# A change to a kernel

A Trainium2 kernel in raw Bass. Each change is traced through the code before it is run; then its result is given, and at the end why.

## The inputs

From the reference program:

~~~python
kernel_name = 'mk_macaron_d1_jaxref_r8_20af90'
~~~

The reference program's inputs, by name, type and shape:

~~~text
L0_attn_x: float32 [8, 256, 128]
L0_attn_Wq: float32 [128, 128]
L0_attn_Wk: float32 [128, 128]
L0_attn_Wv: float32 [256, 128]
L0_attn_Wg: float32 [256, 128]
L0_attn_Wo: float32 [128, 256]
L0_attn_gnorm_w: float32 [64]
L0_ffn_w_red: float32 [128, 16]
L0_ffn_wg: float32 [8, 16]
L0_ffn_w1: float32 [8, 128, 512]
L0_ffn_b1: float32 [8, 512]
L0_ffn_w2: float32 [8, 512, 128]
L0_ffn_b2: float32 [8, 128]
~~~

## The kernel

This version passes the check below. Parts that the changes do not touch are left out, as marked.

~~~python
from contextlib import ExitStack
import numpy as np
import concourse.bass as bass
from concourse import mybir
F32 = mybir.dt.float32
F16 = mybir.dt.float16
I32 = mybir.dt.int32
U32 = mybir.dt.uint32
ALU = mybir.AluOpType
ACT = mybir.ActivationFunctionType
AX = mybir.AxisListType
P = 128
SEQS, T, D = 8, 256, 128
TOKENS = SEQS * T
NT = TOKENS // P
TPS = T // P
E, F, GATE = 8, 512, 16
NF = F // P
NS = (TOKENS + E * (P - 1)) // P
HEADS, DK, DV = 4, 32, 64
VD = HEADS * DV
EPS = 1e-5
ROW_SCALE = 16.0
WEIGHT_SCALE = 64.0
UNSCALE = 1.0 / (ROW_SCALE * WEIGHT_SCALE)
RSQRT_MAGIC = float(0x5F3759DF)
NEWTON_STEPS = 3
C_THRESH = 0
C_IOTA_E = C_THRESH + NT
C_IOTA_S = C_IOTA_E + E
C_BEFORE = C_IOTA_S + NS
C_TOKEN = C_BEFORE + E * E
C_COLS = C_TOKEN + NT
def rope_tables():
    inv_freq = (1.0 / np.float32(10000.0) ** (np.arange(0, DK, 2, dtype=np.float32) / np.float32(DK))).astype(np.float32)
    angle = (np.arange(T, dtype=np.float32)[:, None] * inv_freq[None, :]).astype(np.float64)
    cos = np.tile(np.cos(angle).T, (2 * HEADS, 1))
    sin = np.tile(np.concatenate([-np.sin(angle).T, np.sin(angle).T]), (HEADS, 1))
    gamma = 1.0 - 2.0 ** (-5.0 - np.arange(HEADS))
    grow = np.repeat(gamma[:, None] ** np.arange(T)[None, :], DK, axis=0)
    q_factor = grow * DK ** -0.5 * UNSCALE
    k_factor = UNSCALE / grow
    table = np.stack([cos * q_factor, cos * k_factor, sin * q_factor, sin * k_factor], axis=1)
    return np.ascontiguousarray(table.reshape(P, 4 * T).astype(np.float32))
def small_constants():
    table = np.zeros((P, C_COLS), np.float32)
    table[:, C_THRESH:C_IOTA_E] = P * np.arange(NT)
    table[:, C_IOTA_E:C_IOTA_S] = np.arange(E)
    table[:, C_IOTA_S:C_BEFORE] = np.arange(NS)
    e = np.arange(E)
    table[:, C_BEFORE:C_TOKEN] = (e[None, :] < e[:, None]).astype(np.float32).reshape(-1)
    table[:, C_TOKEN:] = P * np.arange(NT)[None, :] + np.arange(P)[:, None]
    return table
def half_constants():
    i = np.arange(P)
    tile, expert = i // E, i % E
    parts = [
        i[:, None] == i[None, :],
        i[:, None] < i[None, :],
        (expert[:, None] == expert[None, :]) & (tile[:, None] < tile[None, :]),
        np.tile(i, (P, 1)),
        np.ones((P, P)),
        expert[:, None] == np.arange(E)[None, :],
    ]
    return np.concatenate([np.asarray(p, np.float16) for p in parts], axis=1)
def causal_mask():
    i = np.arange(P)
    causal = (i[:, None] <= i[None, :]).astype(np.float32)
    return np.concatenate([np.eye(P, dtype=np.float32), causal, np.ones((P, P), np.float32), causal,
                           (i[:, None] // DV == np.arange(P // DV)[None, :]).astype(np.float32)], axis=1)
class Counter:
    def __init__(self, engine, sem, step=1):
        self.engine, self.sem, self.step, self.count = engine, sem, step, 0
    def mark(self, instruction):
        instruction.then_inc(self.sem, self.step)
        self.count += self.step
        return (self.sem, self.count)
    def wait(self, *marks):
        for m in marks:
            if m is not None:
                self.engine.wait_ge(*m)
def macaron(nc, x, w_proj, w_o, gnorm, w_redT, wg, w1, b1T, w2, b2, rope, consts, halves, masks, out):
    ctx = ExitStack()
    with ctx:
        ctx.enter_context(nc.allow_low_precision("float16 parts are exact splits"))
        def sb(name, shape, dt=F32):
            return ctx.enter_context(nc.sbuf_tensor(name, shape, dt))
        def ring(name, n, shape, dt=F32):
            return [sb(f"{name}{i}", shape, dt) for i in range(n)]
        def sem(name):
            return ctx.enter_context(nc.semaphore(name))
        def dma_counters(name, n):
            return [Counter(None, sem(f"{name}{i}"), 16) for i in range(n)]
# ... lines 94 to 97 left out
        sp = nc.sync
        banks = [ctx.enter_context(nc.psum_tensor(f"bank{i}", [P, 512], F32)) for i in range(8)]
        emptied = [None] * 8
        c32 = sb("c32", [P, C_COLS])
        c16 = sb("c16", [P, 5 * P + E], F16)
        mask_sb = sb("mask_sb", [P, 4 * P + 2])
        rope_sb = sb("rope_sb", [P, 4 * T])
        ident16, before16, tile_before16, iota16, ones16 = (c16[:, k * P:(k + 1) * P] for k in range(5))
        expert16 = c16[:, 5 * P:5 * P + E]
        ident32, score_mask, head_rows = mask_sb[:, 0:P], mask_sb[:, P:4 * P], mask_sb[:, 4 * P:]
        x_sb = sb("x_sb", [P, NT, D])
        row_stats = sb("row_stats", [P, NT, 6])
        row_mean_var = sb("row_mean_var", [P, NT, 2])
        xnT = sb("xnT", [P, 2, TOKENS], F16)
        w_proj32 = sb("w_proj32", [P, 4 * P + 2 * VD])
        w_proj16 = sb("w_proj16", [P, 2, 4 * P + 2 * VD], F16)
# ... lines 114 to 117 left out
        w_stage = sb("w_stage", [P, 2, E * F])
        w1_16 = sb("w1_16", [P, E * NF * 2 * P], F16)
        w2_16 = sb("w2_16", [P, E * NF * 2 * D], F16)
        b1_sb = sb("b1_sb", [P, E * NF])
        b2_sb = sb("b2_sb", [P, E * D])
        rows_dram = [nc.dram_tensor(f"rows{k}", [TOKENS, 2 * D], F16) for k in range(2)]
        y_dram = [nc.dram_tensor(f"y{k}", [NS * P, D], F32) for k in range(2)]
        def load(name, dst, src):
            return Counter(None, sem(f"load_{name}"), 16).mark(sp.dma_start(dst, src))
        LOADS = 2
        x_tiles = x.rearrange("(t p) d -> p t d", p=P)
        x_in = []
        for g in range(LOADS):
            n = NT // LOADS
            x_in.append(load(f"x{g}", x_sb[:, g * n:(g + 1) * n, :], x_tiles[:, g * n:(g + 1) * n, :]))
            if g == 0:
                wg_in = load("wg", wg_sb[:, :], wg)
                w_redT_in = load("w_redT", w_redT_sb[:, :], w_redT)
                masks_in = load("masks", mask_sb[:, :], masks)
                halves_in = load("halves", c16[:, :], halves)
        W_PARTS = 4
        ep = E // W_PARTS
        w1_in, w2_in = [], []
        for g in range(W_PARTS):
            cols = slice(g * ep * F, (g + 1) * ep * F)
            w1_in.append(load(f"w1_{g}", w_stage[:, 0, cols].rearrange("p (e f) -> p e f", e=ep),
                              w1[g * ep:(g + 1) * ep].rearrange("e d f -> d e f")))
        consts_in = load("consts", c32[:, :], consts)
        b1_in = load("b1", b1_sb[:, :], b1T)
        for g in range(W_PARTS):
            cols = slice(g * ep * F, (g + 1) * ep * F)
# ... lines 149 to 181 left out
        COL_GATE = NT // LOADS
        def gate_norms():
            ones = dve.mark(dve.engine.memset(rs_val[:, :], 1.0))
            dve.wait(wg_in)
            m = dve.mark(dve.engine.tensor_tensor(gate_sq[:, :], wg_sb[:, :], wg_sb[:, :], ALU.mult))
            dve.wait(m)
            m = dve.mark(dve.engine.tensor_reduce(gate_ss[:, :], gate_sq[:, :], AX.X, ALU.add))
            dve.wait(m, ones)
            return dve.mark(dve.engine.tensor_scalar(rs_val[0:E, COL_GATE:COL_GATE + 1], gate_ss[:, :], 1e-8, None, ALU.max))
        def gate_weights(rs_ready):
# ... lines 192 to 206 left out
            m = act.mark(act.engine.activation(gate_w16[:, 0, :], gate_w32[:, :], ACT.Copy))
            pool.wait(m)
            return pool.mark(pool.engine.tensor_tensor(gate_w16[:, 1, :], gate_w32[:, :], gate_w16[:, 0, :], ALU.subtract)), scaled
        def weights_hi(hi, src, loaded):
            act.wait(loaded)
            scaled = act.mark(act.engine.activation(src, src, ACT.Copy, scale=WEIGHT_SCALE))
            act.wait(scaled)
            return act.mark(act.engine.activation(hi, src, ACT.Copy))
        def weights_lo(lo, src, hi, hi_ready):
            pool.wait(hi_ready)
            return pool.mark(pool.engine.tensor_tensor(lo, src, hi, ALU.subtract))
        def expert_weights_views(w16, which, g):
            src = w_stage[:, which, g * ep * F:(g + 1) * ep * F].rearrange("p (m c) -> p m c", c=P)
            dst = w16[:, g * ep * 2 * F:(g + 1) * ep * 2 * F].rearrange("p (m h c) -> p m h c", h=2, c=P)
            return src, dst[:, :, 0, :], dst[:, :, 1, :]
        def expert_weights_hi(w16, which, g, loaded):
            src, hi, lo = expert_weights_views(w16, which, g)
            return weights_hi(hi, src, loaded)
        def expert_weights_lo(w16, which, g, hi_ready):
            src, hi, lo = expert_weights_views(w16, which, g)
            return weights_lo(lo, src, hi, hi_ready)
        def split_expert_weights(w16, which, g, loaded):
            return expert_weights_lo(w16, which, g, expert_weights_hi(w16, which, g, loaded))
        def layernorm_stats(tiles, ready):
            marks = []
            for t, m in zip(tiles, ready):
                dve.wait(m)
                marks.append(dve.mark(dve.engine.bn_stats(row_stats[:, t, :], x_sb[:, t, :])))
            for t, m in zip(tiles, marks):
                dve.wait(m)
                m = dve.mark(dve.engine.bn_aggr(row_mean_var[:, t, :], row_stats[:, t, :]))
            return m
        def layernorm_value(col, t0, n, stats_ready, val_read):
            k = ROW_SCALE ** -2
            dve.wait(stats_ready, val_read)
            return dve.mark(dve.engine.tensor_scalar(rs_val[:, col:col + n], row_mean_var[:, t0:t0 + n, 1],
                                                     k, EPS * k, ALU.mult, ALU.add))
        ROW_BUFS = SEQS
# ... lines 245 to 249 left out
        xn16_stored = [None] * ROW_BUFS
        def normalise(seq, buf, col, rs_ready):
            n32 = xn32[buf]
            dve.wait(rs_ready, xn32_read[buf])
            for j in range(TPS):
                t = TPS * seq + j
                m = dve.mark(dve.engine.tensor_scalar(n32[:, j, :], x_sb[:, t, :], row_mean_var[:, t, 0:1],
                                                      rs_out[:, col + j:col + j + 1], ALU.subtract, ALU.mult))
            return m
        def rows_hi(buf, normalised):
            act.wait(normalised, xn16_transposed[buf], xn16_stored[buf])
            return act.mark(act.engine.activation(xn16[buf][:, :, 0, :], xn32[buf][:, :, :], ACT.Copy))
        def rows_lo(buf, hi, lo_engine):
            n32, n16 = xn32[buf], xn16[buf]
            lo_engine.wait(hi)
            lo = lo_engine.mark(lo_engine.engine.tensor_tensor(n16[:, :, 1, :], n32[:, :, :], n16[:, :, 0, :], ALU.subtract))
            xn32_read[buf] = lo
            return lo
        def store_rows(k, seq, buf, split):
            sp.wait_ge(*split)
            rows = rows_dram[k].ap().rearrange("(t p) c -> p t c", p=P)[:, TPS * seq:TPS * (seq + 1), :]
            xn16_stored[buf] = rows_store[buf].mark(
                sp.dma_start(rows, xn16[buf][:, :, :, :].rearrange("p t h d -> p t (h d)")))
            return xn16_stored[buf]
        xnT_read = [None] * SEQS
        def transpose_rows(seq, buf, split, b):
            n16 = xn16[buf]
            b16 = banks[b][:, :].bitcast(F16)
# ... lines 278 to 283 left out
            xn16_transposed[buf] = m
            act.wait(m, xnT_read[seq])
            m = act.mark(act.engine.activation(xnT[:, :, seq * T:(seq + 1) * T],
                                               b16[:, 0:2 * T].rearrange("p (h t) -> p h t", h=2), ACT.Copy))
            emptied[b] = m
            return m
        logits = sb("logits", [P, NT, E])
        def gate_matmuls(seq, xT_ready, w_ready, b):
            def product(j, rows, weights, first, last):
                if j == 0 and first:
                    pe.wait(xT_ready, w_ready, emptied[b])
                t = TPS * seq + j
                m = pe.engine.matmul(banks[b][:, j * E:(j + 1) * E], xnT[:, rows, t * P:(t + 1) * P], gate_w16[:, weights, :],
                                     start=first, stop=last)
                if j == TPS - 1 and last:
                    xnT_read[seq] = pe.mark(m)
            return [lambda j=j, a=a: product(j, *a) for j in range(TPS)
                    for a in ((0, 0, True, False), (0, 1, False, False), (1, 0, False, True))]
        def gate_logits(seq, b):
            act.wait(xnT_read[seq])
            m = act.mark(act.engine.activation(logits[:, TPS * seq:TPS * (seq + 1), :],
                                               banks[b][:, 0:TPS * E].rearrange("p (t e) -> p t e", e=E),
                                               ACT.Copy, scale=UNSCALE))
            emptied[b] = m
            return m
        shape_te = [P, NT, E]
        r_max = sb("r_max", [P, NT])
        r_shift = sb("r_shift", shape_te)
        r_exp = sb("r_exp", shape_te)
        r_sum = sb("r_sum", [P, NT])
        half_score = [sb(f"half_score{k}", [P, NT]) for k in range(2)]
        r_cand = sb("r_cand", shape_te)
        r_expert = sb("r_expert", [P, NT])
        member = sb("member", shape_te, F16)
        count16 = sb("count16", [P, P], F16)
        r_rank = sb("r_rank", shape_te)
        r_total = sb("r_total", [P, E])
        r_cmp = sb("r_cmp", [P, E, NT])
        r_tiles = sb("r_tiles", [P, E])
        r_tri = sb("r_tri", [P, E, E])
        r_start = sb("r_start", [P, E])
        r_start_slot = sb("r_start_slot", [P, E])
        r_posf = sb("r_posf", [P, NT])
        slot_of = [sb(f"slot_of{k}", [P, NT], U32) for k in range(2)]
        r_posi = sb("r_posi", [P, NT], I32)
        r_rowi = sb("r_rowi", [P, NT], I32)
        r_tilei = sb("r_tilei", [P, NT], I32)
        r_rowf = sb("r_rowf", [P, NT])
        r_tilef = sb("r_tilef", [P, NT])
        row_hot = sb("row_hot", [P, NT, P], F16)
        tile_hot = sb("tile_hot", [P, NT, NS])
        tile_token = sb("tile_token", [P, NT, NS], F16)
        token_of = [sb(f"token_of{k}", [P, NS], U32) for k in range(2)]
        s_cmp = sb("s_cmp", [1, NS, E - 1])
        s_expert = sb("s_expert", [1, NS])
        offsets = [sb(f"offsets{k}", [1, 3, NS], I32) for k in range(2)]
        OFF_W, OFF_B1, OFF_B2 = range(3)
        def route(k, logits_ready):
            v = dve.engine
            def step(instruction):
                m = dve.mark(instruction)
                dve.wait(m)
                return m
            def over_experts(a):
                return a.unsqueeze(2).broadcast_to(shape_te)
            dve.wait(logits_ready, consts_in)
            step(v.tensor_reduce(r_max[:, :], logits[:, :, :], AX.X, ALU.max))
            shifted = step(v.tensor_tensor(r_shift[:, :, :], logits[:, :, :], over_experts(r_max[:, :]), ALU.subtract))
            act.wait(shifted)
            exps = act.mark(act.engine.activation(r_exp[:, :, :], r_shift[:, :, :], ACT.Exp))
            iota_e = c32[:, C_IOTA_E:C_IOTA_S].unsqueeze(1).broadcast_to(shape_te)
            step(v.tensor_scalar(r_cand[:, :, :], r_shift[:, :, :], 0.0, float(E), ALU.is_lt, ALU.mult))
            step(v.tensor_tensor(r_cand[:, :, :], r_cand[:, :, :], iota_e, ALU.add))
            step(v.tensor_reduce(r_expert[:, :], r_cand[:, :, :], AX.X, ALU.min))
            m = step(v.tensor_tensor(member[:, :, :], iota_e, over_experts(r_expert[:, :]), ALU.is_equal))
            members = member[:, :, :].rearrange("p t e -> p (t e)")
            counts, ranks, tokens = banks[0], banks[1], banks[2]
            pe.wait(m, emptied[0])
            m = pe.mark(pe.engine.matmul(counts[:, 0:P], members, ones16, start=True, stop=True))
            dve.wait(m)
            m = dve.mark(v.tensor_copy(count16[:, :], counts[:, 0:P]))
            emptied[0] = m
            pe.wait(m, emptied[1])
            pe.engine.matmul(ranks[:, P:P + E], count16[:, :], expert16, start=True, stop=True)
            pe.engine.matmul(ranks[:, 0:P], before16, members, start=True, stop=False)
            ranked = pe.mark(pe.engine.matmul(ranks[:, 0:P], count16[:, :], tile_before16, start=False, stop=True))
            dve.wait(ranked)
            step(v.tensor_copy(r_total[:, :], ranks[:, P:P + E]))
            thresholds = c32[:, C_THRESH:C_IOTA_E].unsqueeze(1).broadcast_to([P, E, NT])
            step(v.tensor_tensor(r_cmp[:, :, :], r_total[:, :].unsqueeze(2).broadcast_to([P, E, NT]), thresholds, ALU.is_gt))
            step(v.tensor_reduce(r_tiles[:, :], r_cmp[:, :, :], AX.X, ALU.add))
            before = c32[:, C_BEFORE:C_TOKEN].rearrange("p (a b) -> p a b", a=E)
            step(v.tensor_tensor(r_tri[:, :, :], r_tiles[:, :].unsqueeze(1).broadcast_to([P, E, E]), before, ALU.mult))
            started = step(v.tensor_reduce(r_start[:, :], r_tri[:, :, :], AX.X, ALU.add))
            step(v.tensor_scalar(r_start_slot[:, :], r_start[:, :], float(P), None, ALU.mult))
            m = step(v.tensor_tensor(r_rank[:, :, :], ranks[:, 0:P].rearrange("p (t e) -> p t e", e=E),
                                     r_start_slot[:, :].unsqueeze(1).broadcast_to(shape_te), ALU.add))
            emptied[1] = m
            step(v.tensor_tensor(r_rank[:, :, :], r_rank[:, :, :], member[:, :, :], ALU.mult))
            step(v.tensor_reduce(r_posf[:, :], r_rank[:, :, :], AX.X, ALU.add))
            step(v.tensor_copy(r_posi[:, :], r_posf[:, :]))
            dve.mark(v.tensor_scalar(r_rowi[:, :], r_posi[:, :], P - 1, None, ALU.bitwise_and))
            split_pos = dve.mark(v.tensor_scalar(r_tilei[:, :], r_posi[:, :], 7, None, ALU.logical_shift_right))
            iota_s = c32[0:1, C_IOTA_S:C_BEFORE].unsqueeze(2).broadcast_to([1, NS, E - 1])
            starts = r_start[0:1, 1:E].unsqueeze(1).broadcast_to([1, NS, E - 1])
            dve.wait(started)
            compared = dve.mark(v.tensor_tensor(s_cmp[:, :, :], starts, iota_s, ALU.is_le))
            dve.wait(split_pos)
            dve.mark(v.tensor_copy(r_rowf[:, :], r_rowi[:, :]))
            located = dve.mark(v.tensor_copy(r_tilef[:, :], r_tilei[:, :]))
            dve.wait(compared)
            experts_known = dve.mark(v.tensor_reduce(s_expert[:, :], s_cmp[:, :, :], AX.X, ALU.add))
            shape_ts = [P, NT, NS]
            iota_ts = c32[:, C_IOTA_S:C_BEFORE].unsqueeze(1).broadcast_to(shape_ts)
            dve.wait(located)
            hot = dve.mark(v.tensor_tensor(tile_hot[:, :, :], iota_ts, r_tilef[:, :].unsqueeze(2).broadcast_to(shape_ts), ALU.is_equal))
            dve.wait(experts_known)
            for row, unit in ((OFF_W, 2 * F), (OFF_B1, NF), (OFF_B2, D)):
                offsets_ready = dve.mark(v.tensor_scalar(offsets[k][:, row, :], s_expert[:, :], float(unit), None, ALU.mult))
            dve.wait(hot)
            dve.mark(v.tensor_tensor(tile_token[:, :, :], tile_hot[:, :, :],
                                     c32[:, C_TOKEN:C_COLS].unsqueeze(2).broadcast_to(shape_ts), ALU.mult))
            pe.wait(emptied[2])
            for t in range(NT):
                m = dve.mark(v.tensor_scalar(row_hot[:, t, :], iota16, r_rowf[:, t:t + 1], None, ALU.is_equal))
                pe.wait(m)
                m = pe.engine.matmul(tokens[:, 0:NS], row_hot[:, t, :], tile_token[:, t, :], start=(t == 0), stop=(t == NT - 1))
            m = pe.mark(m)
            slots_ready = dve.mark(v.tensor_copy(slot_of[k][:, :], r_posf[:, :]))
            dve.wait(m)
            tokens_ready = dve.mark(v.tensor_copy(token_of[k][:, :], tokens[:, 0:NS]))
            emptied[2] = tokens_ready
            dve.wait(exps)
            step(v.tensor_reduce(r_sum[:, :], r_exp[:, :, :], AX.X, ALU.add))
            step(v.reciprocal(half_score[k][:, :], r_sum[:, :]))
            scores_ready = dve.mark(v.tensor_scalar(half_score[k][:, :], half_score[k][:, :], 0.5, None, ALU.mult))
            return slots_ready, scores_ready, tokens_ready, offsets_ready
        GATHERS, SLOTS_T, HIDDEN, RESULTS = 8, 3, 3, 4
        slot_rows = ring("slot_rows", GATHERS, [P, 2, D], F16)
        gather_done = dma_counters("gathered", GATHERS)
        slotT = ring("slotT", SLOTS_T, [P, 2, P], F16)
        hidden32 = ring("hidden32_", HIDDEN, [P, NF, P])
        hidden16 = ring("hidden16_", HIDDEN, [P, 2, NF, P], F16)
        y_sb = ring("y_sb", RESULTS, [P, D])
        y_store = dma_counters("y_stored", RESULTS)
        BANK_T, BANK_UP, BANK_DOWN = (0, 1, 7), (2, 3, 4), (5, 6)
        gathered, transposed, t_copied, up_done, activated, hidden_split, down_done, y_stored = ({} for _ in range(8))
        def load_offsets(eng, k, row, limit, ready):
            regs = [eng.engine.alloc_register(f"off{k}_{row}_{i}") for i in range(NS)]
            eng.wait(ready)
            eng.engine.reg_load(regs, offsets[k][0:1, row, :])
            return [eng.engine.snap(r, min_val=0, max_val=limit) for r in regs]
        def experts(k, rows_stored, tokens_ready, offsets_ready, w1_ready, last_of_w2=None):
            s0, s1 = k * NS, (k + 1) * NS
            w_off = load_offsets(pe, k, OFF_W, (E - 1) * 2 * F, offsets_ready)
            b1_off = load_offsets(act, k, OFF_B1, (E - 1) * NF, offsets_ready)
            b2_off = load_offsets(dve, k, OFF_B2, (E - 1) * D, offsets_ready)
            pool.wait(tokens_ready, *rows_stored)
            pe.wait(w1_ready, *(emptied[b] for b in BANK_T + BANK_UP + BANK_DOWN))
            act.wait(b1_in)
            dve.wait(b2_in)
            def gather(s):
                pool.wait(transposed.get(s - GATHERS))
                gathered[s] = gather_done[s % GATHERS].mark(pool.engine.indirect_dma_start(
                    slot_rows[s % GATHERS][:, :, :].rearrange("p h d -> p (h d)"), None, rows_dram[k].ap(),
                    bass.IndirectOffsetOnAxis(token_of[k][:, s - s0:s - s0 + 1], 0)))
            def transpose(s):
                rows, t16 = slot_rows[s % GATHERS], slotT[s % SLOTS_T]
                b = BANK_T[s % len(BANK_T)]
                b16 = banks[b][:, :].bitcast(F16)
                pe.wait(gathered[s])
                pe.engine.transpose(b16[:, 0:P], rows[:, 0, :], ident16)
                transposed[s] = pe.mark(pe.engine.transpose(b16[:, P:2 * P], rows[:, 1, :], ident16))
                act.wait(transposed[s], up_done.get(s - SLOTS_T))
                t_copied[s] = act.mark(act.engine.activation(t16[:, :, :], b16[:, 0:2 * P].rearrange("p (h t) -> p h t", h=2), ACT.Copy))
                emptied[b] = t_copied[s]
# ... lines 460 to 470 left out
            def activate(s):
                h = hidden32[s % HIDDEN]
                b = BANK_UP[s % len(BANK_UP)]
                act.wait(up_done[s], hidden_split.get(s - HIDDEN))
                bias = b1_sb[:, bass.ds(b1_off[s - s0], NF)]
                for f in range(NF):
                    m = act.mark(act.engine.activation(h[:, f, :], banks[b][:, f * P:(f + 1) * P], ACT.Gelu,
                                                       bias=bias[:, f:f + 1], scale=UNSCALE))
                activated[s] = emptied[b] = m
            def split(s):
                h, parts = hidden32[s % HIDDEN], hidden16[s % HIDDEN]
                dve.wait(activated[s], down_done.get(s - HIDDEN))
                m = dve.mark(dve.engine.tensor_copy(parts[:, 0, :, :], h[:, :, :]))
                dve.wait(m)
                hidden_split[s] = dve.mark(dve.engine.tensor_tensor(parts[:, 1, :, :], h[:, :, :], parts[:, 0, :, :], ALU.subtract))
            def down(s):
                parts = hidden16[s % HIDDEN]
                b = BANK_DOWN[s % len(BANK_DOWN)]
                pe.wait(hidden_split[s])
                for f in range(NF):
                    w = w2_16[:, bass.ds(w_off[s - s0] + 2 * f * D, 2 * D)]
                    if f == 0:
                        pe.engine.matmul(banks[b][:, 0:2 * D], parts[:, 0, f, :], w, start=True, stop=False)
# ... lines 494 to 497 left out
            def finish(s):
                y = y_sb[s % RESULTS]
                b = BANK_DOWN[s % len(BANK_DOWN)]
                dve.wait(down_done[s], y_stored.get(s - RESULTS))
                m = dve.mark(dve.engine.scalar_tensor_tensor(y[:, :], banks[b][:, 0:D], 1.0 / WEIGHT_SCALE,
                                                             b2_sb[:, bass.ds(b2_off[s - s0], D)], ALU.mult, ALU.add))
                dve.wait(m)
                m = dve.mark(dve.engine.scalar_tensor_tensor(y[:, :], banks[b][:, D:2 * D], 1.0 / WEIGHT_SCALE,
                                                             y[:, :], ALU.mult, ALU.add))
                emptied[b] = m
                sp.wait_ge(*m)
                y_stored[s] = y_store[s % RESULTS].mark(sp.dma_start(y_dram[k].ap()[(s - s0) * P:(s - s0 + 1) * P, :], y[:, :]))
            T_AHEAD = SLOTS_T - 1
            for s in range(s0, s0 + GATHERS // 2):
                gather(s)
            w2_ready = last_of_w2() if last_of_w2 is not None else None
            for s in range(s0 + GATHERS // 2, s0 + GATHERS - 1):
                gather(s)
            for s in range(s0, s0 + T_AHEAD):
                transpose(s)
            for s in range(s0, s1 + 2):
                if s + GATHERS - 1 < s1:
                    gather(s + GATHERS - 1)
                if s + T_AHEAD < s1:
                    transpose(s + T_AHEAD)
                if s < s1:
                    up(s)
                    activate(s)
                if s == s0:
                    pe.wait(w2_ready)
                if s0 <= s - 2:
                    down(s - 2)
                if s0 <= s - 1 < s1:
                    split(s - 1)
                if s0 <= s - 2:
                    finish(s - 2)
            return [y_stored[s] for s in range(s1 - RESULTS, s1)]
        BACK = 6
        back = ring("back", BACK, [P, D])
        back_landed = dma_counters("back_landed", BACK)
        fetched, added_back = {}, {}
        def fetch(k, t):
            n = k * NT + t
            pool.wait(added_back.get(n - BACK))
            fetched[n] = back_landed[n % BACK].mark(pool.engine.indirect_dma_start(
                back[n % BACK][:, :], None, y_dram[k].ap(), bass.IndirectOffsetOnAxis(slot_of[k][:, t:t + 1], 0)))
        def add_back(k, t, x_ready=None):
            n = k * NT + t
            dve.wait(fetched[n], x_ready)
            added_back[n] = dve.mark(dve.engine.scalar_tensor_tensor(x_sb[:, t, :], back[n % BACK][:, :], half_score[k][:, t:t + 1],
                                                                     x_sb[:, t, :], ALU.mult, ALU.add))
            return added_back[n]
        rows_stored = []
        group = NT // LOADS
        seqs = group // TPS
        gate_value = gate_norms()
        rs_free = None
        for g in range(LOADS):
            tiles = range(g * group, (g + 1) * group)
            m = layernorm_stats(tiles, [x_in[g]] + [None] * (group - 1))
            m = layernorm_value(0, g * group, group, m, rs_free)
            dve.wait(gate_value if g == 0 else None)
            *_, rs_ready = rsqrt_steps(group + (g == 0), m, [rs_free])
            span = range(g * seqs, (g + 1) * seqs)
            hi, split, xT = {}, {}, {}
            for seq in span:
                normalised = normalise(seq, seq % ROW_BUFS, TPS * seq - g * group, rs_ready)
                hi[seq] = rows_hi(seq % ROW_BUFS, normalised)
            if g == 0:
                gate_ready, _ = gate_weights(rs_ready)
# ... lines 568 to 583 left out
        slots_ready, scores_ready, tokens_ready, offsets_ready = route(0, logits_ready)
        w2_last = expert_weights_hi(w2_16, 1, W_PARTS - 1, w2_in[W_PARTS - 1])
        proj_hi = weights_hi(w_proj16[:, 0, :], w_proj32[:, :], proj_in)
        results_stored = experts(0, rows_stored, tokens_ready, offsets_ready, w1_ready,
                                 lambda: expert_weights_lo(w2_16, 1, W_PARTS - 1, w2_last))
        proj_ready = weights_lo(w_proj16[:, 1, :], w_proj32[:, :], w_proj16[:, 0, :], proj_hi)
        pool.wait(wo_in, gnorm_in)
        wo_ready = pool.mark(pool.engine.tensor_scalar(w_o_sb[:, :, :], w_o_sb[:, :, :], gnorm_sb[:, 0:1], None, ALU.mult))
        CHUNKS = VD // P
# ... lines 593 to 600 left out
        BANK_OUT, BANK_ROWS, BANK_MIX = (0, 1), 2, 7
        BANK_QK, BANK_V, BANK_G = (3, 4), 5, 6
        BANK_SCORE = (3, 4, 5, 6)
        COL_X1, COL_X2, COL_HEAD = 0, TPS, 2 * TPS
        RS_N = COL_HEAD + TPS * HEADS
        (norm1, norm2, split1, split2, xT_ready, qk_done, rot_ready, v_ready, g_ready, scored, masked, mixed,
         squared, heads_gated, projected_out, sums_done, sums_ready, attended) = ({} for _ in range(18))
        def add_first(b):
            tiles = [TPS * b + j for j in range(TPS)]
            added, stats = {}, {}
            def add(t):
                added[t] = add_back(0, t)
            def stat(t):
                dve.wait(added[t])
                stats[t] = dve.mark(dve.engine.bn_stats(row_stats[:, t, :], x_sb[:, t, :]))
            def aggregate(t):
                dve.wait(stats[t])
                stats[t] = dve.mark(dve.engine.bn_aggr(row_mean_var[:, t, :], row_stats[:, t, :]))
# ... lines 619 to 644 left out
        def rotate(b):
            tmp, r = rot_tmp[b % 2], rotated[b % 2]
            dve.wait(rot_ready.get(b - 2))
            for j in range(2):
                dve.wait(qk_done[b, j])
                m = dve.mark(dve.engine.tensor_tensor(tmp[:, j, :], banks[BANK_QK[j]][:, :], rope_sb[:, j * 2 * T:(j + 1) * 2 * T], ALU.mult))
                emptied[BANK_QK[j]] = m
            pool.wait(m, scored.get(b - 2))
            rot_ready[b] = pool.mark(pool.engine.tensor_tensor(r[:, :], tmp[:, 0, :], tmp[:, 1, :], ALU.add))
        def run_next(queue):
            if queue:
                queue.pop(0)()
# ... lines 657 to 703 left out
        def mask(b):
            def head(h):
                dve.wait(scored[b, h], mixed.get(b - 2) if h == 0 else None)
                m = dve.mark(dve.engine.tensor_tensor(weights[b % 2][:, h, :], banks[BANK_SCORE[h]][:, 0:3 * P], score_mask, ALU.mult))
                emptied[BANK_SCORE[h]] = masked[b] = m
            return [lambda h=h: head(h) for h in range(HEADS)]
# ... lines 710 to 721 left out
        def square_heads(b):
            bank = banks[BANK_MIX]
            act.wait(mixed[b], sums_done.get(b - 1))
            squared[b] = act.mark(act.engine.activation(squaresT[:, :, :].rearrange("p c t -> p (c t)"), bank[:, :], ACT.Square))
        def gate_heads(b):
            dve.wait(squared[b], g_ready[b], projected_out.get(b - 2))
            m = dve.mark(dve.engine.tensor_tensor(gatedT[b % 2][:, :, :].rearrange("p c t -> p (c t)"), banks[BANK_MIX][:, :],
                                                  silu_gT[b % 3][:, :, :].rearrange("p c t -> p (c t)"), ALU.mult))
            heads_gated[b] = emptied[BANK_MIX] = m
        def sum_matmuls(b):
            bank = banks[BANK_ROWS]
            per = P // DV
            def product(j, c):
                if j == 0 and c == 0:
                    pe.wait(squared[b], emptied[BANK_ROWS])
                m = pe.engine.matmul(bank[:, j * HEADS + c * per:j * HEADS + (c + 1) * per],
                                     squaresT[:, c, j * P:(j + 1) * P], head_rows, start=True, stop=True)
                if j == TPS - 1 and c == CHUNKS - 1:
                    sums_done[b] = pe.mark(m)
            return [lambda j=j, c=c: product(j, c) for j in range(TPS) for c in range(CHUNKS)]
        def sum_heads(b, val_read):
            act.wait(sums_done[b], val_read)
            sums_ready[b] = act.mark(act.engine.activation(rs_val[:, COL_HEAD:RS_N], banks[BANK_ROWS][:, 0:TPS * HEADS], ACT.Copy,
                                                           bias=EPS, scale=1.0 / DV))
            emptied[BANK_ROWS] = sums_ready[b]
        def project_out(b):
            gT = gatedT[b % 2]
            pe.wait(heads_gated[b], emptied[BANK_OUT[0]], emptied[BANK_OUT[1]])
            for c in range(CHUNKS):
                for j in range(TPS):
                    for r in range(P // DV):
                        rows = slice(r * DV, (r + 1) * DV)
                        col = (c * TPS + j) * D
                        m = pe.engine.matmul(banks[BANK_OUT[r]][:, col:col + D], gT[rows, c, j * P:(j + 1) * P],
                                             w_o_sb[rows, c, :], start=True, stop=True, tile_position=(r * DV, 0))
            projected_out[b] = pe.mark(m)
# ... lines 758 to 771 left out
        def now(i, lag):
            return i - lag if 0 <= i - lag < SEQS else None
        rows2_stored = []
        pool.wait(slots_ready, *results_stored)
        for j in range(TPS):
            fetch(0, j)
        pe.wait(proj_ready, wo_ready)
        dve.wait(rope_in, scores_ready)
        values_ready = []
        rs_free = [rs_free]
        for i in range(SEQS + GATES):
# ... lines 783 to 817 left out
            if mx is not None:
                square_heads(mx)
                gate_heads(mx)
            small = gate_matmuls(gate, x2T_ready, gate_ready, BANK_ROWS) if gate is not None else []
            if proj is not None:
                project_vg(proj, small)
            for product in small:
                product()
            if gate is not None:
                logits_ready = gate_logits(gate, BANK_ROWS)
            small = sum_matmuls(mx) if mx is not None else []
            if sc is not None:
                score(sc, small)
# ... lines 831 to 835 left out
            if att is not None:
                m = add_attention(att, rs_ready)
                values_ready.append(layernorm_value(COL_X2, TPS * att, TPS, m, rs_ready))
            if mx is not None:
                project_out(mx)
            rs_free = [m for m in (norm1.get(norm), norm2.get(norm_2), attended.get(att)) if m is not None] or [rs_ready]
        slots_ready, scores_ready, tokens_ready, offsets_ready = route(1, logits_ready)
        results_stored = experts(1, rows2_stored, tokens_ready, offsets_ready, None)
        out_tiles = out.rearrange("(t p) d -> p t d", p=P)
        out_store = Counter(None, sem("out_stored"), 16)
        pool.wait(slots_ready, *results_stored)
        dve.wait(scores_ready)
        for seq in range(SEQS):
            for j in range(TPS):
                fetch(1, TPS * seq + j)
            for j in range(TPS):
                m = add_back(1, TPS * seq + j)
            sp.wait_ge(*m)
            stored = out_store.mark(sp.dma_start(out_tiles[:, TPS * seq:TPS * (seq + 1), :], x_sb[:, TPS * seq:TPS * (seq + 1), :]))
        sp.wait_ge(*stored)
def kernel(**inputs):
    import concourse.bacc as bacc
    from concourse.bass_utils import run_bass_kernel_spmd
    a = {k: np.asarray(v) for k, v in inputs.items()}
    swap = np.arange(P).reshape(HEADS, 2, DK // 2)[:, ::-1].reshape(-1)
    wq, wk = a["L0_attn_Wq"], a["L0_attn_Wk"]
    arrays = {
        "x": a["L0_attn_x"].reshape(TOKENS, D),
        "w_proj": np.concatenate([wq, wq[swap], wk, wk[swap], a["L0_attn_Wv"], a["L0_attn_Wg"]]).T,
        "w_o": a["L0_attn_Wo"].T,
        "gnorm": np.tile(a["L0_attn_gnorm_w"], 2).reshape(P, 1),
        "w_redT": a["L0_ffn_w_red"].T,
        "wg": a["L0_ffn_wg"],
        "w1": a["L0_ffn_w1"],
        "b1T": a["L0_ffn_b1"].reshape(E * NF, P).T,
        "w2": a["L0_ffn_w2"],
        "b2": a["L0_ffn_b2"],
        "rope": rope_tables(),
        "consts": small_constants(),
        "halves": half_constants(),
        "masks": causal_mask(),
    }
    arrays = {k: np.ascontiguousarray(v) for k, v in arrays.items()}
    nc = bacc.Bacc("TRN2", target_bir_lowering=False, num_devices=1)
    args = [nc.dram_tensor(f"in_{k}", v.shape, mybir.dt.from_np(v.dtype), kind="ExternalInput").ap()
            for k, v in arrays.items()]
    out = nc.dram_tensor("out_x", (TOKENS, D), F32, kind="ExternalOutput").ap()
    macaron(nc, *args, out)
    r = run_bass_kernel_spmd(nc, [{f"in_{k}": v for k, v in arrays.items()}], core_ids=[0])
    return r.results[0]["out_x"].reshape(SEQS, T, D)
~~~

## The check

Each version is built for the chip and then run in the instruction-level simulator with its race detector on. The run must end, and the outputs must be finite and agree with the reference within bounds. A version can fail by a data race, a semaphore race, a deadlock, NaN or inf, wrong values, a read of memory that it has not written, or a refusal by the build. The simulator fills memory that was never written with NaN and refuses most reads of bytes that still belong to an earlier tile.

## Change 1, to the kernel above

~~~diff
--- before.py
+++ after.py
@@ -45,11 +45,11 @@
 def small_constants():
     table = np.zeros((P, C_COLS), np.float32)
     table[:, C_THRESH:C_IOTA_E] = P * np.arange(NT)
-    table[:, C_IOTA_E:C_IOTA_S] = np.arange(E)
+    table[:, C_IOTA_E:C_IOTA_S] = np.arange(E) / E
     table[:, C_IOTA_S:C_BEFORE] = np.arange(NS)
     e = np.arange(E)
     table[:, C_BEFORE:C_TOKEN] = (e[None, :] < e[:, None]).astype(np.float32).reshape(-1)
-    table[:, C_TOKEN:] = P * np.arange(NT)[None, :] + np.arange(P)[:, None]
+    table[:, C_TOKEN:] = P * np.arange(NT)[None, :] + np.arange(P)[:, None] + 1
     return table
 def half_constants():
     i = np.arange(P)
@@ -121,7 +121,8 @@
         b1_sb = sb("b1_sb", [P, E * NF])
         b2_sb = sb("b2_sb", [P, E * D])
         rows_dram = [nc.dram_tensor(f"rows{k}", [TOKENS, 2 * D], F16) for k in range(2)]
-        y_dram = [nc.dram_tensor(f"y{k}", [NS * P, D], F32) for k in range(2)]
+        y_by_slot = nc.dram_tensor("y_by_slot", [NS * P, D], F32)
+        y_by_token = nc.dram_tensor("y_by_token", [1 + TOKENS, D], F32)
         def load(name, dst, src):
             return Counter(None, sem(f"load_{name}"), 16).mark(sp.dma_start(dst, src))
         LOADS = 2
@@ -322,9 +323,9 @@
         r_tiles = sb("r_tiles", [P, E])
         r_tri = sb("r_tri", [P, E, E])
         r_start = sb("r_start", [P, E])
-        r_start_slot = sb("r_start_slot", [P, E])
         r_posf = sb("r_posf", [P, NT])
-        slot_of = [sb(f"slot_of{k}", [P, NT], U32) for k in range(2)]
+        slot_of = sb("slot_of", [P, NT], U32)
+        place_of = sb("place_of", [P, NS], U32)
         r_posi = sb("r_posi", [P, NT], I32)
         r_rowi = sb("r_rowi", [P, NT], I32)
         r_tilei = sb("r_tilei", [P, NT], I32)
@@ -352,8 +353,7 @@
             act.wait(shifted)
             exps = act.mark(act.engine.activation(r_exp[:, :, :], r_shift[:, :, :], ACT.Exp))
             iota_e = c32[:, C_IOTA_E:C_IOTA_S].unsqueeze(1).broadcast_to(shape_te)
-            step(v.tensor_scalar(r_cand[:, :, :], r_shift[:, :, :], 0.0, float(E), ALU.is_lt, ALU.mult))
-            step(v.tensor_tensor(r_cand[:, :, :], r_cand[:, :, :], iota_e, ALU.add))
+            step(v.scalar_tensor_tensor(r_cand[:, :, :], r_shift[:, :, :], 0.0, iota_e, ALU.is_lt, ALU.add))
             step(v.tensor_reduce(r_expert[:, :], r_cand[:, :, :], AX.X, ALU.min))
             m = step(v.tensor_tensor(member[:, :, :], iota_e, over_experts(r_expert[:, :]), ALU.is_equal))
             members = member[:, :, :].rearrange("p t e -> p (t e)")
@@ -368,64 +368,85 @@
             pe.engine.matmul(ranks[:, 0:P], before16, members, start=True, stop=False)
             ranked = pe.mark(pe.engine.matmul(ranks[:, 0:P], count16[:, :], tile_before16, start=False, stop=True))
             dve.wait(ranked)
-            step(v.tensor_copy(r_total[:, :], ranks[:, P:P + E]))
+            own = step(v.tensor_tensor(r_rank[:, :, :], ranks[:, 0:P].rearrange("p (t e) -> p t e", e=E), member[:, :, :], ALU.mult))
+            totals = dve.mark(v.tensor_copy(r_total[:, :], ranks[:, P:P + E]))
+            emptied[1] = totals
+            own_rank = dve.mark(v.tensor_reduce(r_posf[:, :], r_rank[:, :, :], AX.X, ALU.add))
             thresholds = c32[:, C_THRESH:C_IOTA_E].unsqueeze(1).broadcast_to([P, E, NT])
-            step(v.tensor_tensor(r_cmp[:, :, :], r_total[:, :].unsqueeze(2).broadcast_to([P, E, NT]), thresholds, ALU.is_gt))
-            step(v.tensor_reduce(r_tiles[:, :], r_cmp[:, :, :], AX.X, ALU.add))
+            dve.wait(totals)
+            compared = dve.mark(v.tensor_tensor(r_cmp[:, :, :], r_total[:, :].unsqueeze(2).broadcast_to([P, E, NT]), thresholds, ALU.is_gt))
+            dve.wait(own_rank)
+            rank_int = dve.mark(v.tensor_copy(r_posi[:, :], r_posf[:, :]))
+            dve.wait(compared)
+            tiles_known = dve.mark(v.tensor_reduce(r_tiles[:, :], r_cmp[:, :, :], AX.X, ALU.add))
+            dve.wait(rank_int)
+            row_int = dve.mark(v.tensor_scalar(r_rowi[:, :], r_posi[:, :], P - 1, None, ALU.bitwise_and))
+            tile_int = dve.mark(v.tensor_scalar(r_tilei[:, :], r_posi[:, :], 7, None, ALU.logical_shift_right))
             before = c32[:, C_BEFORE:C_TOKEN].rearrange("p (a b) -> p a b", a=E)
-            step(v.tensor_tensor(r_tri[:, :, :], r_tiles[:, :].unsqueeze(1).broadcast_to([P, E, E]), before, ALU.mult))
-            started = step(v.tensor_reduce(r_start[:, :], r_tri[:, :, :], AX.X, ALU.add))
-            step(v.tensor_scalar(r_start_slot[:, :], r_start[:, :], float(P), None, ALU.mult))
-            m = step(v.tensor_tensor(r_rank[:, :, :], ranks[:, 0:P].rearrange("p (t e) -> p t e", e=E),
-                                     r_start_slot[:, :].unsqueeze(1).broadcast_to(shape_te), ALU.add))
-            emptied[1] = m
-            step(v.tensor_tensor(r_rank[:, :, :], r_rank[:, :, :], member[:, :, :], ALU.mult))
-            step(v.tensor_reduce(r_posf[:, :], r_rank[:, :, :], AX.X, ALU.add))
-            step(v.tensor_copy(r_posi[:, :], r_posf[:, :]))
-            dve.mark(v.tensor_scalar(r_rowi[:, :], r_posi[:, :], P - 1, None, ALU.bitwise_and))
-            split_pos = dve.mark(v.tensor_scalar(r_tilei[:, :], r_posi[:, :], 7, None, ALU.logical_shift_right))
-            iota_s = c32[0:1, C_IOTA_S:C_BEFORE].unsqueeze(2).broadcast_to([1, NS, E - 1])
-            starts = r_start[0:1, 1:E].unsqueeze(1).broadcast_to([1, NS, E - 1])
+            dve.wait(tiles_known)
+            earlier = dve.mark(v.tensor_tensor(r_tri[:, :, :], r_tiles[:, :].unsqueeze(1).broadcast_to([P, E, E]), before, ALU.mult))
+            dve.wait(row_int)
+            row_known = dve.mark(v.tensor_copy(r_rowf[:, :], r_rowi[:, :]))
+            dve.wait(tile_int)
+            rank_tile = dve.mark(v.tensor_copy(r_tilef[:, :], r_tilei[:, :]))
+            row_ready = {}
+            def row_mask(t):
+                row_ready[t] = dve.mark(v.tensor_scalar(row_hot[:, t, :], iota16, r_rowf[:, t:t + 1], None, ALU.is_equal))
+            dve.wait(earlier)
+            started = dve.mark(v.tensor_reduce(r_start[:, :], r_tri[:, :, :], AX.X, ALU.add))
+            dve.wait(row_known)
+            row_mask(0)
             dve.wait(started)
-            compared = dve.mark(v.tensor_tensor(s_cmp[:, :, :], starts, iota_s, ALU.is_le))
-            dve.wait(split_pos)
-            dve.mark(v.tensor_copy(r_rowf[:, :], r_rowi[:, :]))
-            located = dve.mark(v.tensor_copy(r_tilef[:, :], r_tilei[:, :]))
-            dve.wait(compared)
-            experts_known = dve.mark(v.tensor_reduce(s_expert[:, :], s_cmp[:, :, :], AX.X, ALU.add))
+            m = dve.mark(v.tensor_tensor(r_rank[:, :, :], r_start[:, :].unsqueeze(1).broadcast_to(shape_te), member[:, :, :], ALU.mult))
+            row_mask(1)
+            dve.wait(m)
+            m = dve.mark(v.tensor_reduce(r_posf[:, :], r_rank[:, :, :], AX.X, ALU.add))
+            row_mask(2)
+            dve.wait(m, rank_tile)
+            located = dve.mark(v.tensor_tensor(r_tilef[:, :], r_posf[:, :], r_tilef[:, :], ALU.add))
+            row_mask(3)
             shape_ts = [P, NT, NS]
             iota_ts = c32[:, C_IOTA_S:C_BEFORE].unsqueeze(1).broadcast_to(shape_ts)
             dve.wait(located)
             hot = dve.mark(v.tensor_tensor(tile_hot[:, :, :], iota_ts, r_tilef[:, :].unsqueeze(2).broadcast_to(shape_ts), ALU.is_equal))
-            dve.wait(experts_known)
+            row_mask(4)
+            dve.wait(hot)
+            tile_ready = dve.mark(v.tensor_tensor(tile_token[:, :, :], tile_hot[:, :, :],
+                                                  c32[:, C_TOKEN:C_COLS].unsqueeze(2).broadcast_to(shape_ts), ALU.mult))
+            pe.wait(tile_ready, emptied[2])
+            for t in range(NT):
+                if t > 4:
+                    row_mask(t)
+                pe.wait(row_ready[t])
+                m = pe.engine.matmul(tokens[:, 0:NS], row_hot[:, t, :], tile_token[:, t, :], start=(t == 0), stop=(t == NT - 1))
+            inverted = pe.mark(m)
+            iota_s = c32[0:1, C_IOTA_S:C_BEFORE].unsqueeze(2).broadcast_to([1, NS, E - 1])
+            starts = r_start[0:1, 1:E].unsqueeze(1).broadcast_to([1, NS, E - 1])
+            step(v.tensor_tensor(s_cmp[:, :, :], starts, iota_s, ALU.is_le))
+            dve.wait(inverted)
+            tokens_ready = dve.mark(v.tensor_scalar(token_of[k][:, :], tokens[:, 0:NS], 1.0, 0.0, ALU.subtract, ALU.max))
+            step(v.tensor_reduce(s_expert[:, :], s_cmp[:, :, :], AX.X, ALU.add))
             for row, unit in ((OFF_W, 2 * F), (OFF_B1, NF), (OFF_B2, D)):
                 offsets_ready = dve.mark(v.tensor_scalar(offsets[k][:, row, :], s_expert[:, :], float(unit), None, ALU.mult))
-            dve.wait(hot)
-            dve.mark(v.tensor_tensor(tile_token[:, :, :], tile_hot[:, :, :],
-                                     c32[:, C_TOKEN:C_COLS].unsqueeze(2).broadcast_to(shape_ts), ALU.mult))
-            pe.wait(emptied[2])
-            for t in range(NT):
-                m = dve.mark(v.tensor_scalar(row_hot[:, t, :], iota16, r_rowf[:, t:t + 1], None, ALU.is_equal))
-                pe.wait(m)
-                m = pe.engine.matmul(tokens[:, 0:NS], row_hot[:, t, :], tile_token[:, t, :], start=(t == 0), stop=(t == NT - 1))
-            m = pe.mark(m)
-            slots_ready = dve.mark(v.tensor_copy(slot_of[k][:, :], r_posf[:, :]))
-            dve.wait(m)
-            tokens_ready = dve.mark(v.tensor_copy(token_of[k][:, :], tokens[:, 0:NS]))
-            emptied[2] = tokens_ready
+            if k == 0:
+                step(v.tensor_scalar(r_tilef[:, :], r_tilef[:, :], float(P), None, ALU.mult))
+                places_ready = dve.mark(v.tensor_tensor(slot_of[:, :], r_tilef[:, :], r_rowf[:, :], ALU.add))
+            else:
+                places_ready = dve.mark(v.tensor_copy(place_of[:, :], tokens[:, 0:NS]))
+            emptied[2] = places_ready
             dve.wait(exps)
             step(v.tensor_reduce(r_sum[:, :], r_exp[:, :, :], AX.X, ALU.add))
             step(v.reciprocal(half_score[k][:, :], r_sum[:, :]))
             scores_ready = dve.mark(v.tensor_scalar(half_score[k][:, :], half_score[k][:, :], 0.5, None, ALU.mult))
-            return slots_ready, scores_ready, tokens_ready, offsets_ready
-        GATHERS, SLOTS_T, HIDDEN, RESULTS = 8, 3, 3, 4
+            return places_ready, scores_ready, tokens_ready, offsets_ready
+        GATHERS, SLOTS_T, HIDDEN, RESULTS = 8, 3, 3, 6
         slot_rows = ring("slot_rows", GATHERS, [P, 2, D], F16)
         gather_done = dma_counters("gathered", GATHERS)
         slotT = ring("slotT", SLOTS_T, [P, 2, P], F16)
         hidden32 = ring("hidden32_", HIDDEN, [P, NF, P])
         hidden16 = ring("hidden16_", HIDDEN, [P, 2, NF, P], F16)
         y_sb = ring("y_sb", RESULTS, [P, D])
-        y_store = dma_counters("y_stored", RESULTS)
+        y_store, y_scatter = dma_counters("y_stored", RESULTS), dma_counters("y_scattered", RESULTS)
         BANK_T, BANK_UP, BANK_DOWN = (0, 1, 7), (2, 3, 4), (5, 6)
         gathered, transposed, t_copied, up_done, activated, hidden_split, down_done, y_stored = ({} for _ in range(8))
         def load_offsets(eng, k, row, limit, ready):
@@ -433,7 +454,7 @@
             eng.wait(ready)
             eng.engine.reg_load(regs, offsets[k][0:1, row, :])
             return [eng.engine.snap(r, min_val=0, max_val=limit) for r in regs]
-        def experts(k, rows_stored, tokens_ready, offsets_ready, w1_ready, last_of_w2=None):
+        def experts(k, rows_stored, tokens_ready, offsets_ready, w1_ready, last_of_w2=None, places_ready=None):
             s0, s1 = k * NS, (k + 1) * NS
             w_off = load_offsets(pe, k, OFF_W, (E - 1) * 2 * F, offsets_ready)
             b1_off = load_offsets(act, k, OFF_B1, (E - 1) * NF, offsets_ready)
@@ -505,8 +526,14 @@
                 m = dve.mark(dve.engine.scalar_tensor_tensor(y[:, :], banks[b][:, D:2 * D], 1.0 / WEIGHT_SCALE,
                                                              y[:, :], ALU.mult, ALU.add))
                 emptied[b] = m
-                sp.wait_ge(*m)
-                y_stored[s] = y_store[s % RESULTS].mark(sp.dma_start(y_dram[k].ap()[(s - s0) * P:(s - s0 + 1) * P, :], y[:, :]))
+                if k == 0:
+                    sp.wait_ge(*m)
+                    store = sp.dma_start(y_by_slot.ap()[(s - s0) * P:(s - s0 + 1) * P, :], y[:, :])
+                else:
+                    pool.wait(m, places_ready)
+                    store = pool.engine.indirect_dma_start(y_by_token.ap(), bass.IndirectOffsetOnAxis(place_of[:, s - s0:s - s0 + 1], 0),
+                                                           y[:, :], None)
+                y_stored[s] = (y_store, y_scatter)[k][s % RESULTS].mark(store)
             T_AHEAD = SLOTS_T - 1
             for s in range(s0, s0 + GATHERS // 2):
                 gather(s)
@@ -540,7 +567,7 @@
             n = k * NT + t
             pool.wait(added_back.get(n - BACK))
             fetched[n] = back_landed[n % BACK].mark(pool.engine.indirect_dma_start(
-                back[n % BACK][:, :], None, y_dram[k].ap(), bass.IndirectOffsetOnAxis(slot_of[k][:, t:t + 1], 0)))
+                back[n % BACK][:, :], None, y_by_slot.ap(), bass.IndirectOffsetOnAxis(slot_of[:, t:t + 1], 0)))
         def add_back(k, t, x_ready=None):
             n = k * NT + t
             dve.wait(fetched[n], x_ready)
@@ -839,20 +866,25 @@
             if mx is not None:
                 project_out(mx)
             rs_free = [m for m in (norm1.get(norm), norm2.get(norm_2), attended.get(att)) if m is not None] or [rs_ready]
-        slots_ready, scores_ready, tokens_ready, offsets_ready = route(1, logits_ready)
-        results_stored = experts(1, rows2_stored, tokens_ready, offsets_ready, None)
+        places_ready, scores_ready, tokens_ready, offsets_ready = route(1, logits_ready)
+        results_stored = experts(1, rows2_stored, tokens_ready, offsets_ready, None, places_ready=places_ready)
+        for m in results_stored:
+            sp.wait_ge(*m)
+        dve.wait(scores_ready)
+        y_tiles = y_by_token.ap()[1:, :].rearrange("(t p) d -> p t d", p=P)
         out_tiles = out.rearrange("(t p) d -> p t d", p=P)
         out_store = Counter(None, sem("out_stored"), 16)
-        pool.wait(slots_ready, *results_stored)
-        dve.wait(scores_ready)
+        result = sb("result", [P, NT, D])
         for seq in range(SEQS):
-            for j in range(TPS):
-                fetch(1, TPS * seq + j)
-            for j in range(TPS):
-                m = add_back(1, TPS * seq + j)
-            sp.wait_ge(*m)
-            stored = out_store.mark(sp.dma_start(out_tiles[:, TPS * seq:TPS * (seq + 1), :], x_sb[:, TPS * seq:TPS * (seq + 1), :]))
-        sp.wait_ge(*stored)
+            tiles = slice(TPS * seq, TPS * (seq + 1))
+            landed = load(f"result{seq}", result[:, tiles, :], y_tiles[:, tiles, :])
+            dve.wait(landed)
+            for t in range(TPS * seq, TPS * (seq + 1)):
+                m = dve.mark(dve.engine.scalar_tensor_tensor(x_sb[:, t, :], result[:, t, :], half_score[1][:, t:t + 1],
+                                                             x_sb[:, t, :], ALU.mult, ALU.add))
+            act.wait(m)
+            stored = out_store.mark(act.engine.dma_start(out_tiles[:, tiles, :], x_sb[:, tiles, :]))
+        act.wait(stored)
 def kernel(**inputs):
     import concourse.bacc as bacc
     from concourse.bass_utils import run_bass_kernel_spmd
~~~

### Trace

1. Hunks, in order.
- `small_constants`: expert iota becomes e/8; token numbers become 1..2048.
- DRAM: `y_dram[0..1]` becomes `y_by_slot` [2944, 128] and `y_by_token` [2049, 128].
- Route buffers: `r_start_slot` goes; `slot_of` is single; `place_of` [P, 23] U32 is new.
- Candidate: two instructions fuse into one `scalar_tensor_tensor`.
- Route body: reordered; touches banks 1 and 2, `r_rank`, `r_posf`, `r_tilef`, `row_hot`, `tile_token`, `emptied[1]`, `emptied[2]`.
- Rings: RESULTS 4 to 6; six `y_scattered` semaphores are added.
- `experts`/`finish`: k=1 scatters from the Pool queue to `y_by_token`.
- `fetch`: reads `y_by_slot` through `slot_of`.
- Tail: loads `result` [P, 16, 128] on SP, adds on DVE, stores from ACT.

2. Does the fused candidate still select the maximum? `(shift < 0) + e/8` gives at most 7/8 for a maximum and at least 1 otherwise. The min is e/8 of the first maximum, exact in fp32, and `is_equal` compares the same values. The printed uses of `C_IOTA_E` are only these, so selection is unchanged.

3. Are the token numbers exact? The largest is 128*15+127+1 = 2048. `tile_token` is F16, which holds integers to 2048 exactly. Each filled (row, tile) receives one nonzero product; an empty slot receives 0. `token_of` = max(v-1, 0), so it is 0..2047, with empties at 0. `place_of` = v, so it is 1..2048, with empties at 0. Both are within bounds.

4. Is the split position still right? Own rank r is obtained by `ranks * member`, then a reduce. Row = r & 127 and tile = (r >> 7) + start. The former position was 128*start + r, so rows are identical. `slot_of` = tile*128 + row for k=0. Values agree.

5. Route dependencies on DVE.
- `own` is a step, so `own_rank` sees `r_rank`.
- `dve.wait(totals)` precedes the compare, and `dve.wait(own_rank)` precedes the `r_posi` copy.
- The second write of `r_rank` follows the `own_rank` wait.
- The second write of `r_posf` follows `dve.wait(rank_int)`.
- `located` waits for `m, rank_tile` before its in-place `r_tilef` add.
- The later scaling of `r_tilef` follows `dve.wait(hot)`.
- `row_mask(0)` follows `dve.wait(row_known)`.
- `s_cmp` reads `r_start` after `dve.wait(started)`.
- `s_expert` is stepped before the offsets.

No read is left unfenced here.

6. Route dependencies on PE. `pe.wait(tile_ready, emptied[2])` comes before t=0, and each t waits `row_ready[t]`: masks 0 to 4 exist already, 5 to 15 are marked inside the loop. For t=0 `start` is true, for t=7 neither flag, for t=15 `stop`. `dve.wait(inverted)` precedes both reads of bank 2. `emptied[2] = places_ready` is a later DVE mark than `tokens_ready`. Bank 1 has two readers, `own` and `totals`, and `emptied[1]` is the later one. In route 1 `row_hot` is rewritten only after route 0's `inverted` was waited for. PSUM is in order.

7. New operands. `tensor_scalar` reads bank 2 and writes U32 in SBUF. `scalar_tensor_tensor` in the candidate has two SBUF inputs, both from partition 0. The scatter reads SBUF and writes DRAM from Pool, where indirect DMA belongs. The final adds use SBUF inputs from partition 0. None breaks an engine rule.

8. The ring of results. s=23 uses `y_sb[5]` and waits `y_stored[17]`, also 17 % 6 = 5. s=29 waits `y_stored[23]`, which is `y_scatter[5]` at 16; s=45 waits `y_stored[39]`, slot 3. The next increment on a slot comes only after DVE waited for its previous one and Pool waited for the resulting `m`. So no semaphore has two transfers in flight.

9. Can Pool lock up? At iteration s it issues `gather(s+7)`, waiting `transposed[s-1]`, then `finish(s-2)` waits its DVE mark. `transpose(s+2)` uses a gather issued at iteration s-5. `down(s-2)` needs `split(s-2)` from iteration s-1. Nothing in the cycle points forward.

10. Are all token rows landed before the load? SP waits the last six scatters, 40..45. Scatter 39 was waited for by DVE in `finish(45)`, whose mark precedes scatter 45; 38 and earlier follow likewise. Every token has one slot, so rows 1..2048 are written before `y_tiles` is read.

11. Tail. `dve.wait(landed)` precedes the two adds; `act.wait(m)` precedes the output DMA; `act.wait(stored)` expects 8*16 = 128. `half_score[1]` is behind `dve.wait(scores_ready)`. The body of `add_attention` is left out; it is not judged.

12. Space. `result` adds 8 KiB per partition and `y_sb` 1 KiB. The attention buffers are left out, so the total cannot be formed.

13. Do two scatters write the same DRAM bytes? 23 slot tiles hold 2944 rows and only 2048 tokens, leaving 896 empty slots, each with place 0. Experts' partial last tiles and the unused trailing tiles all have zeros in `place_of`. Scatter s=44 (column 21) and s=45 (column 22) are examples: if both tiles contain empties, both write row 0 of `y_by_token`. At most 15+8 = 23 tiles can be used, and 896 empties exceed what one tile holds (128), so several scatters always share row 0.

14. Does anything order those scatters? Before scatter 45 Pool waits `m` of `finish(45)`. DVE had waited `y_stored[39]`, not `y_stored[44]`. `pool.wait(m, places_ready)` names no scatter completion. Between neighbours, and up to five apart, only Pool issue order remains. The Trainium skill's page "DMA: Bandwidth & Descriptors" says placement on the same queue or engine does not order two DMAs and that a completion semaphore is needed. The same page says that repeated destination indices within one scatter leave one writer's data; row 0 also has that.

15. Does row 0 affect the answer? `y_by_token.ap()[1:, :]` skips it, so finite values in the output do not depend on which writer wins. The write pair is nevertheless two unordered accesses to one DRAM row, which the check names as a failure. Whether the detector treats transfers on one Pool queue as ordered is not shown.

16. Weighing. Arithmetic, rings and route fences close, and no deadlock or unwritten read is found. The one open fault is the write/write overlap on row 0 by scatters up to five apart, present for any routing because the 896 empties lie in at least 7 of the 23 slot tiles, too many for all of them to be six or more apart. The forecast is a data race at the second or a near later scatter of `experts(1, ...)`, with uncertainty left by the detector's view of one queue.

Verdict before the run: it fails with a data race (chance of passing: 45 in 100).

### Result

The version failed with a data race.

~~~text
RaceCondition: Single-core race (core 0)
WRITE(y_by_token) without proper synchronization with prior op WRITE(y_by_token) that updates y_scattered0 to 16, but this WRITE only waited on y_scattered0 >= 0. Both are SDMA packets (numbered per (queue, engine) ring, over the whole run, in the order their producers registered them): prior is packets on SWDGE queue 0 (qPoolDynamic) engines 9,10,11,12,13,14,15 (#51 on engine 0); current is packets on SWDGE queue 0 (qPoolDynamic) engines 8,9,10,11,12,13,14,15 (#57 on engine 0): the two DMAs spray these bytes over their engines differently (or the simulator does not know which engine moves whi [cut]
Prior Instruction I-6562 :  PL DMACopy out=[dt.float32@y_by_token_set:[[128, 2049], [1, 128]]] in=[dt.float32@y_sb0_set:[[128, 128], [1, 128]], dt.uint32@place_of_set+1:[[23, 128], [1, 1]], R[Pool_last_index_6560]] queue=qPoolDynamic mode=Copy oob_is_err=True cce_op=AluOpType.bypass single_packet=False ant_dge_precooked=False  update:S[y_scattered0]+=16
Current Instruction I-6961 :  PL DMACopy out=[dt.float32@y_by_token_set:[[128, 2049], [1, 128]]] in=[dt.float32@y_sb3_set:[[128, 128], [1, 128]], dt.uint32@place_of_set+4:[[23, 128], [1, 1]], R[Pool_last_index_6959]] queue=qPoolDynamic mode=Copy oob_is_err=True cce_op=AluOpType.bypass single_packet=False ant_dge_precooked=False  update:S[y_scattered3]+=16
~~~

## Trying a fix

Steps 13 and 14 found this: the scatters from `y_sb0` (column 1, s=24) and `y_sb3` (column 4, s=27) both write `y_by_token`, with `y_scattered0` awaited only at 0. Its engine explanation is cut. Each scatter must await its predecessor's completion on Pool; `y_by_slot` stores are disjoint.

~~~diff
--- before.py
+++ after.py
@@ -531,5 +531,5 @@
                     store = sp.dma_start(y_by_slot.ap()[(s - s0) * P:(s - s0 + 1) * P, :], y[:, :])
                 else:
-                    pool.wait(m, places_ready)
+                    pool.wait(m, places_ready, y_stored.get(s - 1))
                     store = pool.engine.indirect_dma_start(y_by_token.ap(), bass.IndirectOffsetOnAxis(place_of[:, s - s0:s - s0 + 1], 0),
                                                            y[:, :], None)
~~~

Pool now issues scatter s only after the full count of scatter s-1, so writes to row 0 form a chain covering all earlier scatters. For s=23 the extra wait names a store that Pool has already waited for. The awaited transfer needs no later Pool instruction, so no deadlock arises, and no space is added. Row 0 repeated inside one scatter remains; the output skips it, and scatter 24 drew no complaint alone. The unreached tail is the main risk. Chance of passing: 86 in 100.

The patched version passed the check.

The pass confirms that waiting for the preceding scatter ends the reported race and deadlocks nothing; the patched version was not run on a chip. It cures the fault but orders more than needed: "Each scatter must await its predecessor's completion" is too strong, since a tile with no empty slot shares no row, and separate dummy rows would need no order. It gives up overlap between scatters, and Pool's later gathers wait too.

## Why change 1 failed

The deciding rule is on the Trainium skill's page "DMA: Bandwidth & Descriptors": two DMAs are ordered by a completion semaphore, not by their queue. Before the change each result went to its own slice, `(s - s0) * P:(s - s0 + 1) * P`, of `y_dram[k]`, so no two stores shared a row and the ring wait for `y_sb` was enough.

On a chip the output would not suffer (not run): `y_by_token.ap()[1:, :]` never reads row 0, and token rows have one writer each. Only the checker objects.

The trace in hindsight. Steps 13 and 14 decided it, and both hold: 896 empties against 128 per tile, and a DVE wait six scatters back. The reported pair is three apart, inside the "up to five apart" of step 14; the later scatter is the fifth of `experts(1, ...)`. The result settles the doubt in step 15 about one Pool queue: the checker does not order these two. Step 11 left `add_attention` unjudged and step 12 could form no total; the patched version carries the same buffers and passed, so space held.

To carry over. When a gather is turned into a scatter with a dummy row for unused slots, count how many scatters hit that row and look for a completion wait between each pair; an unread row still counts as a write race for this checker.
